# A change to a kernel

A Trainium2 kernel in raw Bass. Each change is traced through the code before it is run; then its result is given, and at the end why.

## The inputs

From the reference program:

~~~python
kernel_name = 'mk_xattn_ffn_d1_seqx_r4_3e3110'
~~~

The reference program's inputs, by name, type and shape:

~~~text
x: float32 [1, 2048, 256]
ctx_1024: float32 [1, 1601, 256]
L0_xattn_Wq: float32 [256, 256]
L0_xattn_bq: float32 [256]
L0_xattn_Wk: float32 [256, 256]
L0_xattn_bk: float32 [256]
L0_xattn_Wv: float32 [256, 256]
L0_xattn_bv: float32 [256]
L0_xattn_Wo: float32 [256, 256]
L0_xattn_bo: float32 [256]
L0_ffn_W_in: float32 [256, 1024]
L0_ffn_b_in: float32 [1024]
L0_ffn_W_out: float32 [1024, 256]
L0_ffn_b_out: float32 [256]
~~~

## The kernel

This version passes the check below. Parts that the changes do not touch are left out, as marked.

~~~python
import concourse.bass as bass
from concourse import mybir
from contextlib import ExitStack
import numpy as np
T = 2048
TC = 1601
D = 256
FF = 1024
NA, NB = 128, 16
NS, NG, NJ = 64, 16, 4
NM = 32
TOPK = int(2 * np.log(T))
AF = TC // NB
def shape_tables():
    a, b = np.arange(NA), np.arange(NB)
    F = np.zeros((NA, NS, 2))
    for s in range(NS):
        F[:, s, 0] = np.cos(2 * np.pi * ((s * a) % NA) / NA)
        F[:, s, 1] = -np.sin(2 * np.pi * ((s * a) % NA) / NA)
    F[:, 0, 1] = 1.0 - 2.0 * (a % 2)
    U = np.zeros((NS, NM, NB, 2))
    V = np.zeros((NS, NM, NB, 2))
    sign = np.ones((NS, NM))
    for s in range(NS):
        for m in range(NM):
# ... lines 26 to 30 left out
            elif k < 8:
                f, w, src = NA * k, 2, 0
            else:
                f, w, src = NA // 2 + NA * (k - 8), 2, 1
            th = 2 * np.pi * ((f * b) % T) / T
            c, n = np.cos(th), -np.sin(th)
            if s:
                U[s, m, :, 0], U[s, m, :, 1] = (c, -n) if part == 0 else (n, c)
            else:
                U[s, m, :, src] = c if part == 0 else n
            V[s, m] = U[s, m] * w / T
            if part:
                sign[s, m] = 1.0 if f > T // 2 else -1.0
    P = V * (sign / D)[:, :, None, None]
    UR, UI, W = np.zeros_like(U), np.zeros_like(U), np.zeros_like(V)
    for m in range(NM):
        UR[:, m], UI[:, m] = U[:, m - m % 2], U[:, m - m % 2 + 1]
        W[:, m] = -V[:, m + 1] if m % 2 == 0 else V[:, m - 1]
    UR[0, 1], UI[0, 0:2], W[0, 0:2] = U[0, 1], 0, 0
    rows = [AF + 1 if x < TC - AF * NB else AF for x in range(NB)]
    ind = np.stack([F[0:rows[x]].sum(0) for x in range(NB)], 1)
    def by_row(x):
        return x.reshape(NG, NJ, NM, 32).transpose(1, 2, 0, 3).reshape(128, -1)
    out = {
        "F": F.reshape(NA, 128),
        "UT": U.reshape(NG, NJ, NM, 32).transpose(1, 3, 0, 2).reshape(128, -1),
        "IND": ind.reshape(NG, 128).T,
        "INDF": np.einsum("smbr,sbr->sm", U, ind).reshape(NG, 128).T,
        "U": by_row(U), "P": by_row(P),
        "FR": np.concatenate([F.reshape(NA, NG, NJ, 2).transpose(2, 1, 3, 0).reshape(NS, 256), np.zeros((64, 256))], 0),
        "J": np.kron(np.eye(NJ), np.ones((NM, NG))),
        "JT": np.concatenate([np.kron(np.eye(NJ), np.ones((NG, NM))), np.zeros((64, 128))], 0),
        "G": np.concatenate([np.tile(np.eye(NG), (NJ, 1)), np.zeros((64, NG))], 0),
        "UR": by_row(UR), "UI": by_row(UI), "V": by_row(V), "W": by_row(W),
# ... lines 65 to 67 left out
        "DK": np.concatenate([np.kron(np.eye(NB), np.ones((1, NB))), np.zeros((112, 256))], 0),
        "FS": F.reshape(NA, NG, NJ, 2).transpose(0, 3, 2, 1).reshape(NA, 128),
    }
    at, pos = {}, 0
# ... lines 72 to 75 left out
def build(nc, x, ctx_in, wqT, wkT, wvT, wo, winT, wout, cols, rows, tab, out, at):
    f32, bf16, f16 = mybir.dt.float32, mybir.dt.bfloat16, mybir.dt.float16
    ALU, ACT, AX = mybir.AluOpType, mybir.ActivationFunctionType, mybir.AxisListType
    MAGIC = 12582912.0
    TAKEN, PAST = -3.3e38, -3.0e38
    NCONST = tab.shape[1]
    es = ExitStack()
    with es:
        SL = 4096
        arena = es.enter_context(nc.sbuf_tensor("arena", [128, 9 * SL], f32))
        def slot(n, cols=SL, skip=0):
            return arena[:, n * SL + skip:n * SL + skip + cols]
        xs = slot(0)
        cx = slot(1)
        xh = slot(2)
        xt = slot(3)
        BU = slot(4, 2048).rearrange("p (g c) -> p g c", g=NG)
        NM_ = slot(4, 2048, 2048).rearrange("p (g c) -> p g c", g=NG)
        BUT = slot(3, 2048).rearrange("p (g c) -> p g c", g=NG)
        MIX = slot(3, 2048, 2048).rearrange("p (g c) -> p g c", g=NG)
# ... lines 96 to 99 left out
        H = arena[:, 1 * SL:5 * SL].rearrange("p (f t) -> p f t", f=8)
# ... lines 101 to 105 left out
        def sb(name, shape, dt=f32):
            return es.enter_context(nc.sbuf_tensor(name, shape, dt))
        tabs = sb("tabs", [128, NCONST])
        def tb(name, p=128):
            return tabs[0:p, at[name][0]:at[name][1]]
        def tb3(name):
            return tb(name).rearrange("p (g c) -> p g c", g=NG)
        wqT_s, wkT_s, wvT_s, wo_s = (slot(6, 512, 512 * i).rearrange("p (h n) -> p h n", h=2) for i in range(4))
# ... lines 114 to 120 left out
        colv = sb("colv", [128, 14])
        rowv = sb("rowv", [128, 2 * D])
        scr = sb("scr", [128, 4, 1024])
        scr16 = scr[:].rearrange("p n c -> p (n c)").bitcast(mybir.dt.int16)\
# ... lines 125 to 135 left out
        def small(n, p=128):
            sq[0] += n
            return sm[0:p, sq[0] - n:sq[0]]
# ... lines 139 to 144 left out
        ab, mean, ex, wn, eq, pre, gone = (small(16) for _ in range(7))
        negmx, zr, rz, eqrow, neq = (small(1) for _ in range(5))
        m16 = small(16, NB)
        v16, exv, eqv = small(16), small(16), small(16)
        cand = scr[0:NB, 2, 0:256]
        left = scr[0:NB, 2, 256:256 + 128]
        left2 = scr[:, 2, 512:512 + 256]
        r1, r2 = small(16), small(16)
        wx, wm, wom = small(8), small(8), small(8)
        rf, hrf, wg, rwg = small(8), small(8), small(1), small(1)
        ss1, ss2 = small(8), small(8)
        ym, hm, am, yb, hb = small(4), small(17), small(1), small(1), small(1)
        ysc, hsc, sc1, sc2 = small(1), small(1), small(8), small(1)
        a1, a2, a3 = small(1, 1), small(1, 1), small(1, 1)
        ones = sb("ones", [128, 128])
        inv = sb("inv", [1, 128])
        identb = sb("identb", [128, 128], bf16)
        ps = es.enter_context(nc.psum_tensor("ps", [128, 8, 512], f32))
        def sem(name):
            return es.enter_context(nc.semaphore(name))
        names = ("ld_F ld_wqk ld_x ld_tab ld_wv ld_win ld_wout ld_col ld_row "
                 "pe dve_link act_link pool_const bu_ready xb_ready x2b_ready nz_ready "
                 "xh_a xh_d qt_ready wqk_ready qc_ready bkb_ready qb_ready ownq_ready qbs_ready wvo_ready bvo_ready bvb_ready gram_a gram_d ab_ready own_ready "
                 "ins_ready mean_ready cand_ready v16_ready ex_ready zr_ready eq_ready wn_ready "
                 "w1_ready vh_ready mix_ready bt_ready w2_ready nm_ready os_a os_d x2_d x2_ready sd_ready "
                 "var_ready rs_ready y_a y_d yt_ready am_ready a1_ready ysc_ready wintq_ready winq_ready "
                 "wom_ready wg_ready rf_ready yu_ready yhi_ready yq_ready h_ready hm_ready ha_ready hsc_ready "
                 "yq_scale hu_a hu_d nm_a nm_c hp_ready hhi_ready hq_ready o_ready out_done ct_ready ones_ready rs2_ready pool_chain xt_a xt_d bq_ready identb_ready").split()
        S = {n: sem(n) for n in names}
        ld_ctx = [sem(f"ld_ctx{i}") for i in range(5)]
        ld_rest = sem("ld_rest")
        ld_xs = [sem(f"ld_x{i}") for i in range(4)]
        spec_in = [sem(f"spec_in{i}") for i in range(8)]
        spec_sw = [sem(f"spec_sw{i}") for i in range(4)]
        OPENED = 2
        def x2_by(i):
            return (S["x2_d"], i + 1) if i < OPENED else (S["x2_ready"], i - OPENED + 1)
        order = []
        order += [("HT", 0)] + [("CD", i) for i in range(8)] + [("GG", 0), ("SM", 0)]
        order += [("XD", i) for i in range(4)] + [("WVO", 0)] + [("XD", i) for i in range(4, 8)] + [("BVO", 0)] + [("QP", i) for i in range(8)]
        order += [("QB1", 0), ("GR", 0), ("GR", 1), ("QB2", 0), ("GR", 2), ("GR", 3), ("UU", 0), ("WB", 0), ("WB", 1)]
        order += [("VP", 0), ("IN", 0), ("VP", 1), ("ME", 0), ("TM", 0), ("VP", 2), ("BC", 0)]
        order += [("VP", 3), ("EQ", 0), ("VP", 4), ("W1", 0), ("W2", 0), ("VP", 5), ("VP", 6)]
# ... lines 188 to 196 left out
        emptied = {
# ... lines 198 to 202 left out
            "QB2": lambda i: [(S["qbs_ready"], 1)],
            "XD": lambda i: [(S["xt_a" if i % 2 == 0 else "xt_d"], i // 2 + 1)],
            "QP": lambda i: [(S["qt_ready"], i + 1)],
            "GR": lambda i: [(S["gram_a"], i + 1), (S["gram_d"], i + 1)],
            "WVO": lambda i: [(S["wvo_ready"], 1)],
# ... lines 208 to 220 left out
            "W2": lambda i: [(S["w2_ready"], 2)],
            "OO": lambda i: [(S["os_a" if i % 2 == 0 else "os_d"], i // 2 + 1)],
            "IV": lambda i: [x2_by(i)],
            "TY": lambda i: [(S["yt_ready"], i + 1)],
# ... lines 225 to 231 left out
        ACT_SHARE = (2, 3, 3, 2)
        DVE_ROUNDS = (0,1,3,5,8,10,12)
        def piece(h, n):
            return h[:, n % 8, 1024 * (n // 8):1024 * (n // 8) + 1024]
        def rounded_by(n):
            before = sum(k <= n for k in DVE_ROUNDS)
            return (S["hu_d"], before) if n in DVE_ROUNDS else (S["hu_a"], n + 1 - before)
        def bank(stage, i):
            return ps[:, nth[stage, i] % 8, :]
        def filled(eng, stage, i):
            eng.wait_ge(S["pe"], nth[stage, i] + 1)
        def take_bank(pe, stage, i):
            n = nth[stage, i]
            if n >= 8:
                prev, k = order[n - 8]
                for s, v in emptied[prev](k):
                    pe.wait_ge(s, v)
            return bank(stage, i)
        block = es.enter_context(nc.Block())
        @block.sync
        def _(sp):
            c3 = ctx_in[0, 0:AF * NB, :].rearrange("(a b) d -> a b d", b=NB)
            cs = cx.rearrange("p (b d) -> p b d", b=NB)
            sp.dma_start(tb("F"), tab[:, at["F"][0]:at["F"][1]]).then_inc(S["ld_F"], 16)
            sp.dma_start(cs[0:AF, 0:2, :], c3[:, 0:2, :]).then_inc(ld_ctx[0], 16)
            sp.dma_start(cs[AF:AF + 1, 0, :], ctx_in[0, AF * NB:TC, :]).then_inc(ld_ctx[4], 16)
            sp.dma_start(cs[0:AF, 2:4, :], c3[:, 2:4, :]).then_inc(ld_rest, 16)
            for i in range(1, 4):
                sp.dma_start(cs[0:AF, 4 * i:4 * i + 4, :], c3[:, 4 * i:4 * i + 4, :]).then_inc(ld_ctx[i], 16)
            sp.dma_start(colv[:], cols).then_inc(S["ld_col"], 16)
            x3 = x[0].rearrange("(a b) d -> a (b d)", b=NB)
            for i in range(4):
                sp.dma_start(xs[:, 1024 * i:1024 * i + 1024], x3[:, 1024 * i:1024 * i + 1024]).then_inc(ld_xs[i], 16)
                if i == 1:
                    for w_s, w in ((wqT_s, wqT), (wkT_s, wkT)):
                        sp.dma_start(w_s, w.rearrange("(h p) n -> p h n", p=128)).then_inc(S["ld_wqk"], 16)
            sp.dma_start(wvT_s, wvT.rearrange("(h p) n -> p h n", p=128)).then_inc(S["ld_wv"], 16)
            sp.dma_start(wo_s, wo.rearrange("(h p) n -> p h n", p=128)).then_inc(S["ld_wv"], 16)
            sp.dma_start(tabs[:, at["UT"][0]:NCONST], tab[:, at["UT"][0]:NCONST]).then_inc(S["ld_tab"], 16)
            sp.dma_start(rowv[:], rows[0:1, :].to_broadcast([128, 2 * D])).then_inc(S["ld_row"], 16)
            sp.dma_start(wraw[:, 0:2048].rearrange("p (f d) -> p f d", f=8),
                         winT.rearrange("(f p) d -> p f d", p=128)).then_inc(S["ld_win"], 16)
            sp.dma_start(wraw[:, 2048:4096].rearrange("p (f d) -> p f d", f=8),
                         wout.rearrange("(f p) d -> p f d", p=128)).then_inc(S["ld_wout"], 16)
            os3 = cx.rearrange("p (g c) -> p g c", g=NG)
            or3 = ct.rearrange("p (b c) -> p b c", b=NB)
            for i in range(8):
                sp.wait_ge(S["os_a" if i % 2 == 0 else "os_d"], i // 2 + 1)
                for g in (2 * i, 2 * i + 1) if i % 2 else (2 * i,):
                    sp.dma_start(or3[8 * g:8 * g + 8], os3[:, g, :]).then_inc(spec_in[i], 16)
            o3 = out[0].rearrange("(a b) d -> a (b d)", b=NB)
            for i in range(8):
                sp.wait_ge(S["o_ready"], i + 1)
                sp.dma_start(o3[:, 512 * i:512 * i + 512], xs[:, 512 * i:512 * i + 512]).then_inc(S["out_done"], 16)
            sp.wait_ge(S["out_done"], 8 * 16)
        def reciprocal_root(e, lo, hi, chain, first):
            r, n_, w = rs[:, lo:hi], nt[:, lo:hi], mv[:, lo:hi, 1]
            chain(first)
            chain(e.scalar_tensor_tensor(out=n_, in0=w, scalar=1e-5, in1=r, op0=ALU.add, op1=ALU.mult))
            chain(e.scalar_tensor_tensor(out=n_, in0=n_, scalar=-0.5, in1=r, op0=ALU.mult, op1=ALU.mult))
            chain(e.scalar_tensor_tensor(out=r, in0=n_, scalar=1.5, in1=r, op0=ALU.add, op1=ALU.mult))
            return e.scalar_tensor_tensor(out=nmr[:, lo:hi], in0=mv[:, lo:hi, 0], scalar=-1.0, in1=r,
                                          op0=ALU.mult, op1=ALU.mult)
        @block.gpsimd
        def _(pool):
            g = nc.gpsimd
            chained = [0]
            def chain(ins_):
                chained[0] += 1
                ins_.then_inc(S["pool_chain"], 1)
                pool.wait_ge(S["pool_chain"], chained[0])
            g.memset(ones[:], 1.0).then_inc(S["ones_ready"], 1)
            pool.wait_ge(S["ones_ready"], 1)
            g.memset(one, 1.0)
            g.memset(inv[:], 1.0 / 32767.0)
            g.memset(posM, MAGIC)
            g.memset(eps, 1e-5)
            g.memset(mhalf, -0.5)
            g.memset(BU, 0.0).then_inc(S["pool_const"], 1)
            g.memset(NM_, 0.0).then_inc(S["nz_ready"], 1)
            pool.wait_ge(S["nz_ready"], 1)
            pool.wait_ge(S["ld_tab"], 16)
            g.tensor_copy(identb[:], tb("I")).then_inc(S["identb_ready"], 1)
            pool.wait_ge(S["identb_ready"], 1)
            for j in range(NJ):
                q = slice(32 * j, 32 * j + 32)
                g.tensor_copy(BU[q, :, q], tb3("UT")[q]).then_inc(S["bu_ready"], 1)
                pool.wait_ge(S["bu_ready"], j + 1)
            pool.wait_ge(S["xh_a"], 2)
            pool.wait_ge(S["xh_d"], 2)
            pool.wait_ge(S["ld_row"], 16)
            x3 = xs.rearrange("p (b d) -> p b d", b=NB)
            g.tensor_tensor(x3, x3, rowv[:, 0:D].unsqueeze(1).to_broadcast([128, NB, D]), ALU.add).then_inc(S["xb_ready"], 1)
            pool.wait_ge(S["xb_ready"], 1)
            filled(pool, "QP", 7)
            g.memset(BUT, 0.0).then_inc(S["bt_ready"], 1)
            pool.wait_ge(S["bt_ready"], 1)
            for j in range(NJ):
                q = slice(32 * j, 32 * j + 32)
                g.tensor_copy(BUT[q, :, q], tb3("U")[q]).then_inc(S["bt_ready"], 1)
                pool.wait_ge(S["bt_ready"], j + 2)
            for i in range(0, 8, 2):
                pool.wait_ge(S["os_a"], i // 2 + 1)
                gg = 2 * i + 1
                g.dma_start(ct[8 * gg:8 * gg + 8, :].rearrange("p (b c) -> p b c", b=NB),
                            cx.rearrange("p (g c) -> p g c", g=NG)[:, gg, :]).then_inc(spec_sw[i // 2], 16)
            for k in (2,):
                pool.wait_ge(S["var_ready"], 3 + k)
                q = slice(4 * k, 4 * k + 4)
                chain(g.tensor_scalar(ve, mv[:, q, 1], 1e-5, None, ALU.add))
                chain(g.tensor_tensor(rs[:, q], ve, mhalf.to_broadcast([128, 4]), ALU.pow))
                chain(g.tensor_tensor(nt[:, q], rs[:, q], rs[:, q], ALU.mult))
                chain(g.tensor_tensor(nt[:, q], nt[:, q], ve, ALU.mult))
                chain(g.tensor_scalar(nt[:, q], nt[:, q], -0.5, 1.5, ALU.mult, ALU.add))
                chain(g.tensor_tensor(rs[:, q], rs[:, q], nt[:, q], ALU.mult))
                chain(g.tensor_tensor(nmr[:, q], mv[:, q, 0], rs[:, q], ALU.mult))
                g.tensor_scalar(nmr[:, q], nmr[:, q], -1.0, None, ALU.mult).then_inc(S["rs2_ready"], 1)
                pool.wait_ge(S["rs2_ready"], 1)
            pool.wait_ge(S["yq_ready"], 4)
            g.tensor_tensor(x3, x3, rowv[:, D:2 * D].unsqueeze(1).to_broadcast([128, NB, D]), ALU.add).then_inc(S["x2b_ready"], 1)
        def spread(buf, h, bq):
            v = buf[:, h * 2048:(h + 1) * 2048].rearrange("p (s b r) -> p b s r", b=NB, r=2)
            return v[:, 4 * bq:4 * bq + 4]
        @block.scalar
        def _(act):
            a = nc.scalar
            linked = [0]
            def link(ins_):
                linked[0] += 1
                ins_.then_inc(S["act_link"], 1)
                act.wait_ge(S["act_link"], linked[0])
            act.wait_ge(S["pool_const"], 1)
            a.activation(warm[:, 0:1], one, ACT.Sqrt)
            for i in range(8):
                filled(act, "CD", i)
                a.copy(spread(ct, i % 2, i // 2), bank("CD", i).rearrange("p (b s r) -> p b s r", b=4, r=2)).then_inc(S["ct_ready"], 1)
            x3 = xs.rearrange("p (b d) -> p b d", b=NB)
            xh3 = xh.rearrange("p (b d) -> p b d", b=NB)
            y3 = yn.rearrange("p (b d) -> p b d", b=NB)
            def normalise_x(k):
                act.wait_ge(S["var_ready"], k + 1)
                a.activation(sd[:, 8 * k:8 * k + 8], mv[:, 8 * k:8 * k + 8, 1], ACT.Sqrt, bias=eps).then_inc(S["sd_ready"], 1)
                act.wait_ge(S["rs_ready"], k + 1)
                for b in range(8 * k + 4, 8 * k + 8):
                    ins_ = a.activation(xh3[:, b, :], x3[:, b, :], ACT.Identity, bias=nmr[:, b:b + 1], scale=rs[:, b:b + 1])
                ins_.then_inc(S["xh_a"], 1)
            normalise_x(0)
            filled(act, "GG", 0)
            a.copy(wqk[:].rearrange("p h n -> p (h n)"), bank("GG", 0)).then_inc(S["wqk_ready"], 1)
            filled(act, "SM", 0)
            link(a.copy(wqbk[:], bank("SM", 0)[:, 0:D]))
            link(a.copy(bqbk, bank("SM", 0)[:, D + 2:D + 3]))
            a.mul(bqk, bank("SM", 0)[:, D:D + 2], float(NA)).then_inc(S["qc_ready"], 1)
            normalise_x(1)
            for i in range(0, 8, 2):
                if i == 4:
                    filled(act, "WVO", 0)
                    a.copy(wvo[:].rearrange("p h n -> p (h n)"), bank("WVO", 0)).then_inc(S["wvo_ready"], 1)
                filled(act, "XD", i)
                a.copy(spread(xt, 0, i // 2), bank("XD", i).rearrange("p (b s r) -> p b s r", b=4, r=2)).then_inc(S["xt_a"], 1)
            filled(act, "BVO", 0)
            a.copy(bvo[:], bank("BVO", 0)[:, 0:D]).then_inc(S["bvo_ready"], 1)
            act.wait_ge(S["qc_ready"], 1)
            for i in range(8):
                h, c = i // 4, i % 4
                filled(act, "QP", i)
                dst = qt[:, h * 2048 + c * 512:h * 2048 + c * 512 + 512]
                src = bank("QP", i)
                if c == 0:
                    a.activation(dst[:, 0:32:2], src[:, 0:32:2], ACT.Identity, bias=bqk[:, h:h + 1])
                    a.copy(dst[:, 1:32:2], src[:, 1:32:2])
                    a.copy(dst[:, 32:512], src[:, 32:512]).then_inc(S["qt_ready"], 1)
                else:
                    a.copy(dst, src).then_inc(S["qt_ready"], 1)
            for i in range(4):
                filled(act, "GR", i)
                for j in (0, 1):
                    q = slice(32 * j, 32 * j + 32)
                    ins_ = a.copy(gram[q, 4 * i:4 * i + 4, :],
                                  bank("GR", i).rearrange("p (g c) -> p g c", g=4)[q, :, q])
                ins_.then_inc(S["gram_a"], 1)
            for i in range(2):
                filled(act, "WB", i)
                a.copy(winq[:, i, :], bank("WB", i).bitcast(bf16)).then_inc(S["winq_ready"], 1)
            a.activation(warm[:, 0:1], one, ACT.Exp)
            act.wait_ge(S["v16_ready"], 1)
            link(a.mul(negmx, v16[:, 0:1], -1.0))
            a.activation(exv[:, 0:TOPK], v16[:, 0:TOPK], ACT.Exp, bias=negmx, accum_out=zr)
            a.activation(ex, mean, ACT.Exp, bias=negmx).then_inc(S["ex_ready"], 1)
            def mixed(*units):
                for i in units:
                    filled(act, "MX", i)
                    a.copy(MIX[:, 4 * i:4 * i + 4, :].rearrange("p g c -> p (g c)"), bank("MX", i)).then_inc(S["mix_ready"], 1)
            def place(h):
                act.wait_ge(S["nm_c"], h + 1)
                gs = slice(8 * h, 8 * h + 8)
                for j in (0, 1):
                    q = slice(32 * j, 32 * j + 32)
                    ins_ = a.copy(NM_[q, gs, q].rearrange("p g (r b) -> p g b r", r=2),
                                  pr1[q, gs].rearrange("p g (b r) -> p g b r", r=2))
                ins_.then_inc(S["nm_a"], 1)
            place(0)
            mixed(0, 1)
            place(1)
            for i in range(0, 8, 2):
                if i == 2:
                    mixed(2, 3)
                filled(act, "OO", i)
                a.copy(cx[:, 512 * i:512 * i + 512], bank("OO", i)).then_inc(S["os_a"], 1)
            a.activation(warm[:, 0:1], one, ACT.Sqrt)
            def transposed(k):
                for i in (2 * k, 2 * k + 1):
                    filled(act, "TY", i)
                    a.copy(qt.rearrange("p (h t) -> p h t", h=2)[:, :, 256 * i:256 * i + 256],
                           bank("TY", i).rearrange("p (h t) -> p h t", h=2)).then_inc(S["yt_ready"], 1)
            def normalise(k):
                act.wait_ge(*(S["rs2_ready"], 1) if k == 2 else (S["rs_ready"], 4 if k == 3 else 3))
                for b in range(4 * k, 4 * k + ACT_SHARE[k]):
                    ins_ = a.activation(y3[:, b, :], x3[:, b, :], ACT.Identity, bias=nmr[:, b:b + 1], scale=rs[:, b:b + 1])
                ins_.then_inc(S["y_a"], 1)
            def x2_copy(*units):
                for i in units:
                    filled(act, "IV", i)
                    a.copy(xs[:, 512 * i:512 * i + 512], bank("IV", i)).then_inc(S["x2_ready"], 1)
            def deviation(lo, hi):
                act.wait_ge(S["var_ready"], hi + 2)
                a.activation(sd[:, 4 * lo:4 * hi], mv[:, 4 * lo:4 * hi, 1], ACT.Sqrt, bias=eps).then_inc(S["sd_ready"], 1)
            x2_copy(2, 3, 4)
# ... lines 460 to 472 left out
            a.activation(warm[:, 1:2], one, ACT.Gelu)
            act.wait_ge(S["yq_scale"], 1)
            act.wait_ge(S["yt_ready"], 8)
            yt3 = qt.rearrange("p (h t) -> p h t", h=2)
            for h in range(2):
                a.mul(yhi[:, h, 0:512], yt3[:, h, 0:512], ysc).then_inc(S["yhi_ready"], 1)
            for c in range(1, 4):
                a.mul(yhi[:, :, 512 * c:512 * c + 512], yt3[:, :, 512 * c:512 * c + 512], ysc)\
                 .then_inc(S["yhi_ready"], 1)
            act.wait_ge(S["ysc_ready"], 1)
            for n in range(32):
                c, f = n // 8, n % 8
                filled(act, "M1", n)
                a.activation(H[:, f, 512 * c:512 * c + 512], bank("M1", n), ACT.Gelu,
                             bias=colv[:, 6 + f:7 + f], scale=sc1[:, f:f + 1]).then_inc(S["h_ready"], 1)
            act.wait_ge(S["hsc_ready"], 1)
            def rounded(n):
                if n >= 4:
                    act.wait_ge(S["hq_ready"], n - 3)
                a.activation(scr[:, n % 4, :], piece(H, n),
                             ACT.Identity, bias=posM, scale=hsc).then_inc(S["hu_a"], 1)
            def high(n):
                a.mul(piece(Hhi, n), piece(H, n), hrf[:, n % 8:n % 8 + 1]).then_inc(S["hhi_ready"], 1)
# ... lines 496 to 500 left out
        def _(dve):
            v = nc.vector
            linked = [0]
            def link(ins_):
                linked[0] += 1
                ins_.then_inc(S["dve_link"], 1)
                dve.wait_ge(S["dve_link"], linked[0])
            x3 = xs.rearrange("p (b d) -> p b d", b=NB)
            xh3 = xh.rearrange("p (b d) -> p b d", b=NB)
            def vproj(i):
                filled(dve, "VP", i)
                for k in range(2):
                    gg = 2 * i + k
                    ins_ = v.scalar_tensor_tensor(out=xh[:, 256 * gg:256 * gg + 256], in0=bvo[:],
                                                  scalar=tb("IND")[:, gg:gg + 1],
                                                  in1=bank("VP", i)[:, 256 * k:256 * k + 256],
                                                  op0=ALU.mult, op1=ALU.add)
                ins_.then_inc(S["vh_ready"], 1)
            def spread_bins(dst, src):
                return v.tensor_tensor(dst.rearrange("s (g b r) -> s g b r", g=NG, r=2),
                                       src[0:NS, 0:NM].rearrange("s (r b) -> s b r", r=2).unsqueeze(1).to_broadcast([NS, NG, NB, 2]),
                                       tb("G", NS).unsqueeze(2).unsqueeze(3).to_broadcast([NS, NG, NB, 2]), ALU.mult)
            def normalise_x(k):
                dve.wait_ge(S["sd_ready"], k + 1)
                reciprocal_root(v, 8 * k, 8 * k + 8, link, v.reciprocal(rs[:, 8 * k:8 * k + 8], sd[:, 8 * k:8 * k + 8])).then_inc(S["rs_ready"], 1)
                for b in range(8 * k, 8 * k + 4):
                    ins_ = v.tensor_scalar(xh3[:, b, :], x3[:, b, :], mv[:, b, 0:1], rs[:, b:b + 1], ALU.subtract, ALU.mult)
                ins_.then_inc(S["xh_d"], 1)
            dve.wait_ge(S["ld_col"], 16)
            v.tensor_copy(bkb, colv[:, 0:2].unsqueeze(2).to_broadcast([128, 2, 128])).then_inc(S["bkb_ready"], 1)
            v.tensor_copy(bvb, colv[:, 4:6].unsqueeze(2).to_broadcast([128, 2, 128])).then_inc(S["bvb_ready"], 1)
            def statistics_x(*chunks):
                for i in chunks:
                    dve.wait_ge(ld_xs[i], 16)
                    for b in range(4 * i, 4 * i + 4):
                        ins_ = v.bn_stats(st[:, b, :], x3[:, b, :])
                    if i % 2:
                        link(ins_)
                        for b in range(4 * i - 4, 4 * i + 4):
                            ins_ = v.bn_aggr(mv[:, b, :], st[:, b, :])
                        ins_.then_inc(S["var_ready"], 1)
# ... lines 542 to 551 left out
            dve.wait_ge(S["qc_ready"], 1)
            dve.wait_ge(S["xh_a"], 2)
            for b in range(NB):
                ins_ = v.tensor_tensor_reduce(out=cx[:, 256 * b:256 * b + 256], in0=xh3[:, b, :], in1=wqbk[:], scale=1.0, scalar=0.0,
                                              op0=ALU.mult, op1=ALU.add, accum_out=qb[:, b:b + 1])
            link(ins_)
            v.tensor_scalar(qb, qb, bqbk, None, ALU.add).then_inc(S["qb_ready"], 1)
            dve.wait_ge(S["ld_win"], 16)
            win3 = wraw[:, 0:2048].rearrange("p (f d) -> p f d", f=8)
# ... lines 561 to 565 left out
            for f in range(8):
                link(v.tensor_scalar(wtmp, win3[:, f, :], ss1[:, f:f + 1], MAGIC, ALU.mult, ALU.add))
                link(v.tensor_scalar(winq_t[:, f, :], wtmp, MAGIC, None, ALU.subtract))
            dve.wait_ge(S["ld_tab"], 16)
            filled(dve, "QB1", 0)
            spread_bins(ownq, bank("QB1", 0)).then_inc(S["ownq_ready"], 1)
# ... lines 572 to 593 left out
            link(v.tensor_tensor(own.rearrange("s (g c) -> s g c", g=NG), bank("IN", 0)[0:NS, :].rearrange("s (g c) -> s g c", g=NG),
                                 tb("G", NS).unsqueeze(2).to_broadcast([NS, NG, NM]), ALU.mult))
            v.tensor_reduce(ins[:], own.rearrange("s (g c) -> s c g", g=NG), AX.X, ALU.add).then_inc(S["own_ready"], 1)
            vproj(1)
            filled(dve, "ME", 0)
# ... lines 599 to 631 left out
            for h in range(2):
# ... lines 633 to 640 left out
                link(v.tensor_tensor(pr2[:, gs], tb3("W")[:, gs], r2[:, gs].unsqueeze(2).to_broadcast([128, 8, 32]), ALU.mult))
                v.tensor_tensor(pr1[:, gs], pr1[:, gs], pr2[:, gs], ALU.add).then_inc(S["nm_c"], 1)
                dve.wait_ge(S["nm_c"], h + 1)
                for j in (2, 3):
# ... lines 645 to 654 left out
            def os_copy(i):
                filled(dve, "OO", i)
                v.tensor_copy(cx[:, 512 * i:512 * i + 512], bank("OO", i)).then_inc(S["os_d"], 1)
            os_copy(1)
            dve.wait_ge(S["ld_wout"], 16)
# ... lines 660 to 675 left out
            def statistics(k):
                for i in (2 * k, 2 * k + 1):
                    dve.wait_ge(*x2_by(i))
                    for b in (2 * i, 2 * i + 1):
                        ins_ = v.bn_stats(st[:, b, :], x3[:, b, :])
                link(ins_)
                for b in range(4 * k, 4 * k + 4):
                    ins_ = v.bn_aggr(mv[:, b, :], st[:, b, :])
                ins_.then_inc(S["var_ready"], 1)
            def roots(lo, hi, n):
                dve.wait_ge(S["sd_ready"], n)
                reciprocal_root(v, 4 * lo, 4 * hi, link, v.reciprocal(rs[:, 4 * lo:4 * hi], sd[:, 4 * lo:4 * hi]))\
                    .then_inc(S["rs_ready"], 1)
                dve.wait_ge(S["rs_ready"], n)
            def normalise(k):
                for b in range(4 * k + ACT_SHARE[k], 4 * k + 4):
                    ins_ = v.tensor_scalar(y3[:, b, :], x3[:, b, :], mv[:, b, 0:1], rs[:, b:b + 1], ALU.subtract, ALU.mult)
                ins_.then_inc(S["y_d"], 1)
            def largest(k):
                dve.wait_ge(S["y_a"], k + 1)
                dve.wait_ge(S["y_d"], k + 1)
                return v.tensor_reduce(ym[:, k:k + 1], y3[:, 4 * k:4 * k + 4, :].rearrange("p b d -> p (b d)"), AX.X,
                                       ALU.max, apply_absolute_value=True)
# ... lines 699 to 723 left out
            def y_round(c):
                v.tensor_scalar(scr[:, c, :].rearrange("p (h t) -> p h t", h=2), yt3[:, :, 512 * c:512 * c + 512],
                                ysc, MAGIC, ALU.mult, ALU.add).then_inc(S["yu_ready"], 1)
            def y_low(c):
                dve.wait_ge(S["yu_ready"], c + 1)
                v.tensor_tensor(ylo[:, :, 512 * c:512 * c + 512], scr16[:, c, :].rearrange("p (h t) -> p h t", h=2),
                                yhi[:, :, 512 * c:512 * c + 512], ALU.subtract).then_inc(S["yq_ready"], 1)
# ... lines 731 to 761 left out
            def rounded(n):
                if n >= 4:
                    dve.wait_ge(S["hq_ready"], n - 3)
                v.tensor_scalar(scr[:, n % 4, :], piece(H, n), hsc, MAGIC, ALU.mult, ALU.add).then_inc(S["hu_d"], 1)
            def low(n):
                f = n % 8
                dve.wait_ge(S["hhi_ready"], n + 1)
                dve.wait_ge(*rounded_by(n))
                part = (Hlo5 if f < 4 else Hlo8)[:, f % 4, 1024 * (n // 8):1024 * (n // 8) + 1024]
                v.scalar_tensor_tensor(out=part, in0=scr16[:, n % 4, :], scalar=rf[:, f:f + 1], in1=piece(Hhi, n),
                                       op0=ALU.mult, op1=ALU.subtract).then_inc(S["hq_ready"], 1)
            def final(i):
                filled(dve, "M2", i)
                v.scalar_tensor_tensor(out=xs[:, 512 * i:512 * i + 512], in0=bank("M2", i), scalar=sc2,
                                       in1=xs[:, 512 * i:512 * i + 512], op0=ALU.mult, op1=ALU.add)\
                 .then_inc(S["o_ready"], 1)
            rounded(0)
            link(v.tensor_scalar(sc2, hb, 1.0 / 127.0, None, ALU.mult))
            link(v.tensor_scalar(sc2, sc2, wg, None, ALU.mult))
            dve.wait_ge(S["x2b_ready"], 1)
            for n in range(16):
                if n + 1 in DVE_ROUNDS:
# ... lines 784 to 790 left out
        def _(pe):
            t = nc.tensor
            F = tb("F")
            def done(ins_):
                ins_.then_inc(S["pe"], 1)
            def keep_clock(i, n):
                o = take_bank(pe, "HT", i)
                for _ in range(n):
                    last = t.matmul(o[:, 0:256], ones[:].bitcast(bf16)[:, 0:128], ones[:].bitcast(bf16), start=True, stop=True)
                done(last)
# ... lines 801 to 804 left out
            for i in range(8):
# ... lines 806 to 809 left out
                for k in range(4):
                    if i == 0 and k == 2:
                        pe.wait_ge(ld_rest, 16)
                    b = 4 * bq + k
                    n = AF + 1 if b < TC - AF * NB else AF
                    last = t.matmul(o[:, 128 * k:128 * k + 128], cx[0:n, 256 * b + 128 * h:256 * b + 128 * h + 128],
                                    F[0:n, :], start=True, stop=True)
                done(last)
# ... lines 818 to 836 left out
            def vproj(i):
                o = take_bank(pe, "VP", i)
                for m in range(2):
                    for k in range(2):
                        c0 = 2048 * k + 128 * (2 * i + m)
                        last = t.matmul(o[:, 256 * m:256 * m + 256], ct[:, c0:c0 + 128], wvo[:, k, :],
                                        start=(k == 0), stop=(k == 1))
                done(last)
            for i in range(8):
# ... lines 846 to 854 left out
                if h == 0:
                    pe.wait_ge(S["xh_a" if bq % 2 else "xh_d"], bq // 2 + 1)
                o = take_bank(pe, "XD", i)
                for k in range(4):
# ... lines 859 to 870 left out
            for i in range(8):
                h, c = i // 4, i % 4
                o = take_bank(pe, "QP", i)
                for k in range(2):
                    last = t.matmul(o, wqk[:, k, 128 * h:128 * h + 128], xt[:, 2048 * k + 512 * c:2048 * k + 512 * c + 512],
                                    start=(k == 0), stop=(k == 1))
                done(last)
            pe.wait_ge(S["ld_tab"], 16)
            pe.wait_ge(S["qb_ready"], 1)
            o = take_bank(pe, "QB1", 0)
# ... lines 881 to 883 left out
            def gramian(i):
                pe.wait_ge(S["qt_ready"], 5 + i)
                o = take_bank(pe, "GR", i)
                for m in range(4):
                    g = 4 * i + m
                    for k in range(2):
                        c0 = 2048 * k + 128 * g
                        last = t.matmul(o[:, 128 * m:128 * m + 128], ct[:, c0:c0 + 128], qt[:, c0:c0 + 128],
                                        start=(k == 0), stop=(k == 1))
                done(last)
            def second_step(i):
                pe.wait_ge(S["gram_a"], i + 1)
                pe.wait_ge(S["gram_d"], i + 1)
                for g in range(4 * i, 4 * i + 4):
                    last = t.matmul(bank("UU", 0)[:, 32 * g:32 * g + 32], BU[:, g, :], gram[:, g, :], start=True, stop=True)
                return last
            pe.wait_ge(S["ct_ready"], 8)
            gramian(0)
            gramian(1)
            pe.wait_ge(S["ownq_ready"], 1)
            o = take_bank(pe, "QB2", 0)
            done(t.matmul(o, tb("JT", NS), ownq, start=True, stop=True))
            pe.wait_ge(S["bu_ready"], NJ)
            take_bank(pe, "UU", 0)
            second_step(0)
            gramian(2)
            second_step(1)
            gramian(3)
            second_step(2)
            done(second_step(3))
            for h in range(2):
                o = take_bank(pe, "WB", h).bitcast(bf16)
                for f in range(8):
                    last = t.transpose(o[:, 128 * f:128 * f + 128], winq_t[:, f, 128 * h:128 * h + 128], identb[:])
                done(last)
            pe.wait_ge(S["wvo_ready"], 1)
            vproj(0)
            pe.wait_ge(S["ab_ready"], 1)
            o = take_bank(pe, "IN", 0)
            done(t.matmul(o[0:NS, :], tb("J"), pr2.rearrange("p g c -> p (g c)"), start=True, stop=True))
            vproj(1)
            pe.wait_ge(S["own_ready"], 1)
            o = take_bank(pe, "ME", 0)
            for r in range(2):
                last = t.matmul(o[:, 0:NB], tb("FR", NS)[:, 128 * r:128 * r + 128], ins[:, r:NM:2],
                                start=(r == 0), stop=(r == 1))
            done(last)
            pe.wait_ge(S["mean_ready"], 1)
            o = take_bank(pe, "TM", 0)
            done(t.transpose(o[0:NB, 0:128], mean, tb("I")))
            vproj(2)
            pe.wait_ge(S["cand_ready"], 1)
# ... lines 936 to 951 left out
            vproj(6)
            def mix(*units):
                for i in units:
                    pe.wait_ge(S["nm_ready"], i // 2 + 1)
                    pe.wait_ge(S["nm_a"], i // 2 + 1)
                    o = take_bank(pe, "MX", i)
                    for m in range(4):
                        g = 4 * i + m
                        last = t.matmul(o[:, 128 * m:128 * m + 128], BUT[:, g, :], NM_[:, g, :], start=True, stop=True)
                    done(last)
            def attend(*units):
                for i in units:
                    pe.wait_ge(S["vh_ready"], i + 1)
                    pe.wait_ge(S["mix_ready"], i // 2 + 1)
                    o = take_bank(pe, "OO", i)
                    for m in range(2):
                        g = 2 * i + m
                        last = t.matmul(o[:, 256 * m:256 * m + 256], MIX[:, g, :], xh[:, 256 * g:256 * g + 256],
                                        start=True, stop=True)
                    done(last)
            pe.wait_ge(S["nz_ready"], 1)
            pe.wait_ge(S["bt_ready"], NJ + 1)
            mix(0, 1)
            vproj(7)
            attend(0, 1)
            mix(2, 3)
            attend(2, 3, 4, 5, 6, 7)
            def open_sums(lo, hi):
                pe.wait_ge(S["xb_ready"], 1)
                for i in range(lo, hi):
                    t.matmul(take_bank(pe, "IV", i), tb("I"), xs[:, 512 * i:512 * i + 512], start=True, stop=False)
            open_sums(OPENED, 8)
            for i in range(8):
                pe.wait_ge(spec_in[i], 32 if i % 2 else 16)
            for i in range(4):
                pe.wait_ge(spec_sw[i], 16)
            for i in range(8):
                o = take_bank(pe, "IV", i) if i < OPENED else bank("IV", i)
                done(t.matmul(o, tb("FT"), ct[:, 512 * i:512 * i + 512], start=(i < OPENED), stop=True))
            for i in range(8):
                pe.wait_ge(S["y_a"], i // 2 + 1)
                pe.wait_ge(S["y_d"], i // 2 + 1)
                o = take_bank(pe, "TY", i)
                for h in range(2):
                    for m in range(2):
                        b = 2 * i + m
                        last = t.transpose(o[:, 256 * h + 128 * m:256 * h + 128 * m + 128],
                                           yn[:, 256 * b + 128 * h:256 * b + 128 * h + 128], tb("I"))
                done(last)
                if i % 2:
                    keep_clock(1 + i // 2, (20, 12, 6, 4)[i // 2])
            pe.wait_ge(S["am_ready"], 1)
# ... lines 1004 to 1010 left out
            def hidden_units(n, count, c, f):
                o = [take_bank(pe, "M1", n + k) for k in range(count)]
                for h in range(2):
                    pe.wait_ge(S["yhi_ready"], h + 1 if c == 0 else c + 2)
                    for k in range(count):
                        fs = slice(128 * (f + k), 128 * (f + k) + 128)
                        t.matmul(o[k], winq[:, h, fs], yhi[:, h, 512 * c:512 * c + 512], start=(h == 0), stop=False)
                pe.wait_ge(S["yq_ready"], c + 1)
                for k in range(count):
                    for h in range(2):
                        fs = slice(128 * (f + k), 128 * (f + k) + 128)
                        last = t.matmul(o[k], winq[:, h, fs], ylo[:, h, 512 * c:512 * c + 512], start=False, stop=(h == 1))
                    done(last)
# ... lines 1024 to 1042 left out
            def product(o, k, part, c, f, start=False, stop=False):
                t0 = 128 * (8 * c + k)
                return t.matmul(o[k // 2][:, 256 * (k % 2):256 * (k % 2) + 256], part[:, t0:t0 + 128], woutq[:, f, :],
                                start=start, stop=stop)
            for c in range(2):
                o = [take_bank(pe, "M2", 4 * c + k) for k in range(4)]
                for f in range(7):
                    for part, ready in ((Hhi[:, f], S["hhi_ready"]), ((Hlo5 if f < 4 else Hlo8)[:, f % 4], S["hq_ready"])):
                        pe.wait_ge(ready, 8 * c + f + 1)
                        for k in range(8):
# ... lines 1053 to 1060 left out
def kernel(x, ctx_1024, L0_xattn_Wq, L0_xattn_bq, L0_xattn_Wk, L0_xattn_bk, L0_xattn_Wv, L0_xattn_bv,
# ... lines 1062 to 1064 left out
    def cols(v):
        return np.asarray(v).reshape(-1, 128).T
# ... lines 1067 to 1077 left out
    aps = {k: nc.dram_tensor(k + "_dram", v.shape, mybir.dt.from_np(v.dtype), kind="ExternalInput").ap()
           for k, v in arrays.items()}
    out = nc.dram_tensor("out_dram", (1, T, D), mybir.dt.float32, kind="ExternalOutput").ap()
# ... lines 1081 to 1084 left out
~~~

## The check

Each version is built for the chip and then run in the instruction-level simulator with its race detector on. The run must end, and the outputs must be finite and agree with the reference within bounds. A version can fail by a data race, a semaphore race, a deadlock, NaN or inf, wrong values, a read of memory that it has not written, or a refusal by the build. The simulator fills memory that was never written with NaN and refuses most reads of bytes that still belong to an earlier tile. The race detector takes semaphore waits and drains, with what follows from them, as order. Queue order serves between TensorE's matmuls and transposes, except in the row-tile case below; on another engine it does not order a compute instruction's write after an earlier compute instruction's read, whatever the distance. It also counts as data races, when nothing orders them, two engines on one PSUM bank and 32-partition quadrant, reads included; two matmuls from different row tiles of one tiling mode into one bank and quadrant; and two Pool instructions in which different Q7 cores both read or both write the same 16 partitions, the cores being counted from each operand's start partition. A wait on an engine's compute instruction covers its earlier compute instructions. Most reads of SBUF or PSUM bytes last written under another tensor's name are refused, padding included.

## Change 1, to the kernel above

~~~diff
--- before.py
+++ after.py
@@ -163,7 +163,7 @@
         def sem(name):
             return es.enter_context(nc.semaphore(name))
         names = ("ld_F ld_wqk ld_x ld_tab ld_wv ld_win ld_wout ld_col ld_row "
-                 "pe dve_link act_link pool_const bu_ready xb_ready x2b_ready nz_ready "
+                 "pe dve_link act_link pool_const bu_ready bo_ready bt_zero x2b_ready nz_ready "
                  "xh_a xh_d qt_ready wqk_ready qc_ready bkb_ready qb_ready ownq_ready qbs_ready wvo_ready bvo_ready bvb_ready gram_a gram_d ab_ready own_ready "
                  "ins_ready mean_ready cand_ready v16_ready ex_ready zr_ready eq_ready wn_ready "
                  "w1_ready vh_ready mix_ready bt_ready w2_ready nm_ready os_a os_d x2_d x2_ready sd_ready "
@@ -277,8 +277,11 @@
             or3 = ct.rearrange("p (b c) -> p b c", b=NB)
             for i in range(8):
                 sp.wait_ge(S["os_a" if i % 2 == 0 else "os_d"], i // 2 + 1)
-                for g in (2 * i, 2 * i + 1) if i % 2 else (2 * i,):
+                for g in (2 * i, 2 * i + 1) if i % 2 else (2 * i,) if i else ():
                     sp.dma_start(or3[8 * g:8 * g + 8], os3[:, g, :]).then_inc(spec_in[i], 16)
+                if i == 1:
+                    sp.wait_ge(S["bo_ready"], 1)
+                    sp.dma_start(or3[0:8], os3[:, 0, :]).then_inc(spec_in[0], 16)
             o3 = out[0].rearrange("(a b) d -> a (b d)", b=NB)
             for i in range(8):
                 sp.wait_ge(S["o_ready"], i + 1)
@@ -313,28 +316,19 @@
             pool.wait_ge(S["ld_tab"], 16)
             g.tensor_copy(identb[:], tb("I")).then_inc(S["identb_ready"], 1)
             pool.wait_ge(S["identb_ready"], 1)
-            for j in range(NJ):
-                q = slice(32 * j, 32 * j + 32)
-                g.tensor_copy(BU[q, :, q], tb3("UT")[q]).then_inc(S["bu_ready"], 1)
-                pool.wait_ge(S["bu_ready"], j + 1)
-            pool.wait_ge(S["xh_a"], 2)
-            pool.wait_ge(S["xh_d"], 2)
+            filled(pool, "QP", 7)
+            g.memset(BUT, 0.0).then_inc(S["bt_zero"], 1)
+            pool.wait_ge(S["bt_zero"], 1)
             pool.wait_ge(S["ld_row"], 16)
-            x3 = xs.rearrange("p (b d) -> p b d", b=NB)
-            g.tensor_tensor(x3, x3, rowv[:, 0:D].unsqueeze(1).to_broadcast([128, NB, D]), ALU.add).then_inc(S["xb_ready"], 1)
-            pool.wait_ge(S["xb_ready"], 1)
-            filled(pool, "QP", 7)
-            g.memset(BUT, 0.0).then_inc(S["bt_ready"], 1)
-            pool.wait_ge(S["bt_ready"], 1)
-            for j in range(NJ):
-                q = slice(32 * j, 32 * j + 32)
-                g.tensor_copy(BUT[q, :, q], tb3("U")[q]).then_inc(S["bt_ready"], 1)
-                pool.wait_ge(S["bt_ready"], j + 2)
             for i in range(0, 8, 2):
                 pool.wait_ge(S["os_a"], i // 2 + 1)
                 gg = 2 * i + 1
                 g.dma_start(ct[8 * gg:8 * gg + 8, :].rearrange("p (b c) -> p b c", b=NB),
                             cx.rearrange("p (g c) -> p g c", g=NG)[:, gg, :]).then_inc(spec_sw[i // 2], 16)
+                if i == 0:
+                    g.tensor_tensor(cx[0:NB, 0:D], cx[0:NB, 0:D], rowv[0:NB, 0:D], ALU.add).then_inc(S["bo_ready"], 1)
+                    pool.wait_ge(S["bo_ready"], 1)
+            x3 = xs.rearrange("p (b d) -> p b d", b=NB)
             for k in (2,):
                 pool.wait_ge(S["var_ready"], 3 + k)
                 q = slice(4 * k, 4 * k + 4)
@@ -391,6 +385,10 @@
                 a.copy(spread(xt, 0, i // 2), bank("XD", i).rearrange("p (b s r) -> p b s r", b=4, r=2)).then_inc(S["xt_a"], 1)
             filled(act, "BVO", 0)
             a.copy(bvo[:], bank("BVO", 0)[:, 0:D]).then_inc(S["bvo_ready"], 1)
+            act.wait_ge(S["ld_tab"], 16)
+            for j in range(NJ):
+                q = slice(32 * j, 32 * j + 32)
+                a.copy(BU[q, :, q], tb3("UT")[q]).then_inc(S["bu_ready"], 1)
             act.wait_ge(S["qc_ready"], 1)
             for i in range(8):
                 h, c = i // 4, i % 4
@@ -413,6 +411,10 @@
             for i in range(2):
                 filled(act, "WB", i)
                 a.copy(winq[:, i, :], bank("WB", i).bitcast(bf16)).then_inc(S["winq_ready"], 1)
+            act.wait_ge(S["bt_zero"], 1)
+            for j in range(NJ):
+                q = slice(32 * j, 32 * j + 32)
+                a.copy(BUT[q, :, q], tb3("U")[q]).then_inc(S["bt_ready"], 1)
             a.activation(warm[:, 0:1], one, ACT.Exp)
             act.wait_ge(S["v16_ready"], 1)
             link(a.mul(negmx, v16[:, 0:1], -1.0))
@@ -911,6 +913,7 @@
             gramian(3)
             second_step(2)
             done(second_step(3))
+            pe.wait_ge(S["identb_ready"], 1)
             for h in range(2):
                 o = take_bank(pe, "WB", h).bitcast(bf16)
                 for f in range(8):
@@ -970,15 +973,15 @@
                                         start=True, stop=True)
                     done(last)
             pe.wait_ge(S["nz_ready"], 1)
-            pe.wait_ge(S["bt_ready"], NJ + 1)
+            pe.wait_ge(S["bt_ready"], NJ)
             mix(0, 1)
             vproj(7)
             attend(0, 1)
             mix(2, 3)
             attend(2, 3, 4, 5, 6, 7)
             def open_sums(lo, hi):
-                pe.wait_ge(S["xb_ready"], 1)
                 for i in range(lo, hi):
+                    pe.wait_ge(ld_xs[i // 2], 16)
                     t.matmul(take_bank(pe, "IV", i), tb("I"), xs[:, 512 * i:512 * i + 512], start=True, stop=False)
             open_sums(OPENED, 8)
             for i in range(8):
~~~

### Trace

1. Hunks in order.
 - Names: `xb_ready` goes, `bo_ready` and `bt_zero` come.
 - Sync: the g=0 transfer from `cx` to `ct` moves into trip i=1, behind `bo_ready`.
 - Pool: the `BU` copies, the `xs` bias add and the `BUT` copies go. The `BUT` memset now signals `bt_zero`. A [16, 256] add on `cx` signals `bo_ready`. `x3` is defined later.
 - Scalar: four `BU` copies after `bvo`, and four `BUT` copies after the WB copies.
 - Tensor: new wait on `identb_ready` before WB; `bt_ready` threshold NJ+1 becomes NJ; `open_sums` waits on `ld_xs[i // 2]` instead of `xb_ready`.

2. Semaphores. One more name than before, on top of roughly 115; the Trainium skill gives 256 on the core, of which some are reserved, so space is no issue. No printed line still uses `xb_ready`. Parts of kernel are left out, so unseen uses are not judged.

3. `BU` on Scalar. Who wrote those bytes before? `g.memset(BU, 0.0)` increments `pool_const`, and Scalar begins with `act.wait_ge(S["pool_const"], 1)`. The source is `tb3("UT")`, loaded under `ld_tab`, on which the new line waits for 16. That DMA is issued by sync before any compute-dependent wait, so it cannot block. For j=0, q=0:32; for j=3, q=96:128. Both sides are [32, 16, 32] f32 in SBUF, with 32-aligned starts. Four increments by one engine give `bu_ready`=4, and Tensor waits for NJ=4. Closed.

4. `BUT` on Scalar. The bytes lie in slot 3 over `xt`. Can the memset hit `xt` while QP still reads it? `filled(pool, "QP", 7)` stands before the memset, and Tensor had waited for the `xt` writers. Then `bt_zero` reaches 1, and Scalar waits for it before writing. Scalar has passed its QP and WB waits by then, and Pool needs only QP 7, so no cycle forms. The increments are now 4 instead of 1+4=5, and the threshold is NJ=4. Tensor therefore sees all four blocks before `mix(0, 1)`. Closed.

5. Which orders hung on the removed Pool block?
 - `identb` was covered by `bu_ready`, since Pool copied it first. Now Tensor waits on `identb_ready` directly before the WB transposes.
 - `NM_` zeroing: Scalar in `place` and Vector in its j=2,3 copies must come after `nz_ready`. Pool waits for `nz_ready` before writing `identb`; Tensor waits for `identb_ready` before WB. Scalar waits on WB, and Vector waits on IN and ME, which follow WB. Scalar also waits on `bt_zero`. Ordered.
 - Pool's waits on `xh_a` and `xh_d` are gone. Its later writes to `rs[:, 8:12]`, `nt` and `nmr` follow `var_ready` 5 from Vector, which had waited `xh_a` 2 and whose own earlier instructions that wait covers. Closed.

6. `xs` with no bias. Tensor reads units 2 to 7. i=2 and 3 wait on `ld_xs[1]`, i=4 and 5 on `ld_xs[2]`, i=6 and 7 on `ld_xs[3]`. Unit i starts at column 512i and chunk k covers 1024k to 1024k+1023, so the map is right. Does another engine write `xs` meanwhile? The Pool write is gone; `x2_copy` waits for IV of the unit. Reads by `normalise_x` must precede those writes: Tensor waited `xh_a` and `xh_d` up to 2 at XD, so a writer waiting on IV inherits both. Vector's addition for units 0 and 1 is in lines left out; its values must now carry the bias from the spectrum.

7. Does the bias land rightly? `place` stores `NM_` columns as (r b), so OO row p = 32j + 16r + b. For g=0, rows 0 to 15 are s=0, r=0, b=0..15. The DMA maps 128 rows onto `or3[0:8]`, [8, 16, 256], so they all fill `ct` row 0, the coefficient (s=0, r=0). `F[:, 0, 0]` is cos 0 = 1 for every a, and the weight w/T sits in `V` and `P`, not in `F`. If `FT` is plain F transposed (its line is left out), the inverse adds exactly bo once for every (a, b) token. The structure, with all weights in `V`, supports this. All 16 rows cover b, and units 0 and 1 receive it through IV too. Rows r=1 (Nyquist) are rightly untouched. The normalised x that feeds queries was taken before the bias in both versions.

8. The `cx` add as an access. It reads and writes `cx[0:16, 0:256]` after Pool's `os_a` 1, whose Scalar copy wrote columns 0 to 511. The Pool DMA in flight for gg=1 reads columns 256 to 511, disjoint. Vector's `os_copy(1)` writes 512 onward. Are GpSimd operands legal? All are SBUF, f32, with start partition 0, so one core handles them. `rowv` has been waited for by `ld_row` 16.

9. Sync loop. i=0: wait `os_a` 1, empty tuple. i=1: wait `os_d` 1, g=2 and 3 give `spec_in[1]`=32; then `bo_ready` 1, and g=0 gives `spec_in[0]`=16. i=2: g=4, 16. i=7: g=14 and 15, 32. Tensor waits for 16 on even i and 32 on odd i: equal. The g=0 read follows Scalar's write (`os_a`) and Pool's (`bo_ready`).
 Could the late issue deadlock? Pool needs only `os_a` 1 and `ld_row`; no cycle. Is the `ct` overwrite safe? OO 0 follows `vproj(7)` on Tensor, the last printed reader of `ct` columns. A later writer over `cx` waits through IV, hence through `spec_in[0]`, hence `bo_ready`.

10. Weighing. No printed place is unordered, and every count matches. The riskiest new access is Pool's in-place write on `cx`; it is closed by the `os_a` wait before it and by `sp.wait_ge(S["bo_ready"], 1)` before the only DMA that reads it. The residual risk is the hidden `FT` scaling and hidden waits. The forecast is a pass.

Verdict before the run: it passes the check (chance of passing: 88 in 100).

### Result

The version passed the check.

## Why change 1 passed

A near version failed with a data race:

~~~text
RaceCondition: Single-core race (core 0)
READ(identb) without proper synchronization with prior op WRITE(identb) which is Pool instruction #13, but this READ is only synchronized with Pool instructions through #11.
Prior Instruction I-123 :  PL TensorCopy wait:S[ld_tab]>=16 out=[dt.bfloat16@identb_set:[[128, 128], [1, 128]]] in=[dt.float32@tabs_set+4336:[[4976, 128], [1, 128]]]  update:S[identb_ready]++1
[cut]
~~~

From that version to this one:

~~~diff
--- before.py
+++ after.py
@@ -914,4 +914,5 @@
             second_step(2)
             done(second_step(3))
+            pe.wait_ge(S["identb_ready"], 1)
             for h in range(2):
                 o = take_bank(pe, "WB", h).bitcast(bf16)
~~~

The easiest place to break was `identb`. Pool writes it with `g.tensor_copy(identb[:], tb("I"))`, and the WB transposes read it on TensorE.

In the kernel before the change no printed TensorE wait named `identb_ready`. The order came indirectly: Pool copied `identb`, then made the `BU` copies that incremented `bu_ready`, and TensorE waited for `bu_ready` to reach NJ. The change moves those copies to ScalarE, so of Pool's work `bu_ready` now proves only what ScalarE had waited for. Of Pool's work, the printed ScalarE waits before the `BU` copies name only `pool_const` (the `BU` memset), which comes before the `identb` copy.

The near version lacks `pe.wait_ge(S["identb_ready"], 1)`, the only line that differs. Its message names the `identb` read, the write as Pool #13, and order only through #11. That #11 is likely the `BU` memset, with the `NM_` memset between. The added wait sits directly before the transposes and covers the write.

The same wait also orders the `NM_` memset for engines that follow WB, since Pool waits for `nz_ready` before the `identb` copy.

The rule is the check's, which takes semaphore waits as order. The Trainium skill's overview agrees that engines synchronise only through semaphores. A chip run without the wait: not run.

The trace in hindsight. The forecast was right. Step 5 decided it: it listed the orders that went with the removed Pool block, saw that `bu_ready` had covered `identb`, and closed that with the new wait. Recounted: `bt_ready` gets 4 increments against NJ = 4; `spec_in` reaches 16 on even units and 32 on odd ones; `ld_xs[i // 2]` fits 512-column units in 1024-column chunks.

The pass settles, for the check, the doubts on `FT` in step 7, on the addition for units 0 and 1 in step 6, and on hidden waits. Steps 6 and 7 leaned on left-out lines there, and step 5 leaned on Vector's wait for IN, which is not printed; its wait for ME is.

To carry over. When copies that increment a semaphore move to another engine, list every earlier write of the old engine that a wait on that semaphore also covered, and check that each such write still has a wait before its reader.
